# A change to a kernel

A Trainium2 kernel in raw Bass. Each change is traced through the code before it is run; then its result is given, and at the end why.

## The reference

~~~python
import numpy as np
import jax
import jax.numpy as jnp
def _softmax(x, axis=-1):
    return jax.nn.softmax(x, axis=axis)
def _gelu(x):
    return jax.nn.gelu(x, approximate=True)
def _silu(x):
    return jax.nn.silu(x)
def _sigmoid(x):
    return jax.nn.sigmoid(x)
def _layernorm(x, axis=-1, eps=1e-05):
    m = jnp.mean(x, axis=axis, keepdims=True)
    v = jnp.var(x, axis=axis, keepdims=True)
    return (x - m) / jnp.sqrt(v + eps)
def _scatter_add(tgt, idx, src, axis=0):
    return tgt.at[idx].add(src)
def _segment_sum(src, seg, n):
    return jax.ops.segment_sum(src, seg, n)
kernel_name = 'mk_prb_d1_jaxref_r4_488456'
def setup_inputs(seed: int=0):
    np.random.seed(seed)
    _w = jnp.asarray
    def _L0_attn_setup():
        import jax, jax.numpy as jnp
        import numpy as np
        B, L, D = (4, 1024, 256)
        LN_EPS = 1e-05
        SCAN_EPS = 1e-08
        key = jax.random.key(seed)
        ks = jax.random.split(key, 5)
        s = 1.0 / np.sqrt(D)
        return {'X': jax.random.normal(ks[0], (B, L, D), dtype=jnp.float32), 'Wa': jax.random.normal(ks[1], (D, D), dtype=jnp.float32) * s, 'ba': jnp.zeros((D,), dtype=jnp.float32), 'Wb': jax.random.normal(ks[2], (D, D), dtype=jnp.float32) * s, 'bb': jnp.zeros((D,), dtype=jnp.float32), 'Wc': jax.random.normal(ks[3], (D, D), dtype=jnp.float32) * s, 'bc': jnp.zeros((D,), dtype=jnp.float32), 'gamma': jnp.ones((D,), dtype=jnp.float32), 'beta': jnp.zeros((D,), dtype=jnp.float32), 'h0': jax.random.normal(ks[4], (1, D), dtype=jnp.float32)}
    _L0_attn_in = _L0_attn_setup()
    def _L0_ffn_setup():
        import jax, jax.numpy as jnp
        import numpy as np
        EMB = 256
        FF = 4 * EMB
        def _ternary(w):
            scale = jnp.maximum(jnp.mean(jnp.abs(w)), 1e-08)
            w_t = jnp.clip(jnp.round(w / scale), -1.0, 1.0)
            return w + jax.lax.stop_gradient(w_t - w)
        key = jax.random.key(seed)
        kx, k1, k2, kb1, kb2 = jax.random.split(key, 5)
        x = jax.random.normal(kx, (4, 512, EMB), dtype=jnp.float32)
        lim1 = 1.0 / np.sqrt(EMB)
        lim2 = 1.0 / np.sqrt(FF)
        W1 = jax.random.uniform(k1, (FF, EMB), jnp.float32, -lim1, lim1)
        b1 = jax.random.uniform(kb1, (FF,), jnp.float32, -lim1, lim1)
        W2 = jax.random.uniform(k2, (EMB, FF), jnp.float32, -lim2, lim2)
        b2 = jax.random.uniform(kb2, (EMB,), jnp.float32, -lim2, lim2)
        return {'x': x, 'W1': W1, 'b1': b1, 'W2': W2, 'b2': b2}
    _L0_ffn_in = _L0_ffn_setup()
    _d = {'L0_attn_X': _L0_attn_in['X'], 'L0_attn_Wa': _L0_attn_in['Wa'], 'L0_attn_ba': _L0_attn_in['ba'], 'L0_attn_Wb': _L0_attn_in['Wb'], 'L0_attn_bb': _L0_attn_in['bb'], 'L0_attn_Wc': _L0_attn_in['Wc'], 'L0_attn_bc': _L0_attn_in['bc'], 'L0_attn_gamma': _L0_attn_in['gamma'], 'L0_attn_beta': _L0_attn_in['beta'], 'L0_attn_h0': _L0_attn_in['h0'], 'L0_ffn_W1': _L0_ffn_in['W1'], 'L0_ffn_b1': _L0_ffn_in['b1'], 'L0_ffn_W2': _L0_ffn_in['W2'], 'L0_ffn_b2': _L0_ffn_in['b2']}
    _x0 = _d['L0_attn_X']
    _d['L0_attn_X'] = jax.random.normal(jax.random.fold_in(jax.random.key(seed), 1), (4, 1024, 256), dtype=_x0.dtype)
    del _x0
    return _d
def reference(L0_attn_X, L0_attn_Wa, L0_attn_ba, L0_attn_Wb, L0_attn_bb, L0_attn_Wc, L0_attn_bc, L0_attn_gamma, L0_attn_beta, L0_attn_h0, L0_ffn_W1, L0_ffn_b1, L0_ffn_W2, L0_ffn_b2):
    def _L0_attn_ref(X, Wa, ba, Wb, bb, Wc, bc, gamma, beta, h0):
        import jax, jax.numpy as jnp
        import numpy as np
        B, L, D = (4, 1024, 256)
        LN_EPS = 1e-05
        SCAN_EPS = 1e-08
        mu = jnp.mean(X, axis=-1, keepdims=True)
        var = jnp.mean(jnp.square(X - mu), axis=-1, keepdims=True)
        Z = (X - mu) * jax.lax.rsqrt(var + LN_EPS) * gamma + beta
        A = jax.nn.sigmoid(jnp.einsum('bld,ed->ble', Z, Wa) + ba)
        P = jnp.cumprod(A, axis=1)
        Bx = jnp.einsum('bld,ed->ble', Z, Wb) + bb
        S = jnp.cumsum(Bx / (P + SCAN_EPS), axis=1)
        h = P * (h0[:, None, :] + S)
        C = jnp.einsum('bld,ed->ble', Z, Wc) + bc
        return C * h + X
    def _L0_ffn_ref(x, W1, b1, W2, b2):
        import jax, jax.numpy as jnp
        import numpy as np
        EMB = 256
        FF = 4 * EMB
        def _ternary(w):
            scale = jnp.maximum(jnp.mean(jnp.abs(w)), 1e-08)
            w_t = jnp.clip(jnp.round(w / scale), -1.0, 1.0)
            return w + jax.lax.stop_gradient(w_t - w)
        h = jnp.einsum('bsd,fd->bsf', x, _ternary(W1)) + b1
        h = jax.nn.gelu(h, approximate=False)
        out = jnp.einsum('bsf,df->bsd', h, _ternary(W2)) + b2
        return out
    x = L0_attn_X
    xn = _layernorm(x, axis=-1)
    x = x + _L0_attn_ref(xn, L0_attn_Wa, L0_attn_ba, L0_attn_Wb, L0_attn_bb, L0_attn_Wc, L0_attn_bc, L0_attn_gamma, L0_attn_beta, L0_attn_h0) + _L0_ffn_ref(xn, L0_ffn_W1, L0_ffn_b1, L0_ffn_W2, L0_ffn_b2)
    return x
_drawn_inputs = setup_inputs
def setup_inputs(seed=0):
    import zlib
    import numpy as np
    out = dict(_drawn_inputs(seed))
    spreads = {'L0_attn_ba': (0.0, 0.8),
     'L0_attn_bb': (0.0, 2.0),
     'L0_attn_bc': (0.0, 2.0),
     'L0_attn_gamma': (1.0, 0.6),
     'L0_attn_beta': (0.0, 0.8)}
    factors = {'L0_attn_Wa': 8.0,
     'L0_attn_Wb': 8.0,
     'L0_attn_Wc': 8.0,
     'L0_attn_h0': 39.373,
     'L0_ffn_b1': 24.272,
     'L0_ffn_b2': 64.0}
    for name, (base, spread) in spreads.items():
        noise = np.random.default_rng([zlib.crc32(name.encode()), seed]).standard_normal(out[name].shape)
        drawn = base * np.exp(spread * noise) if base else spread * noise
        out[name] = jnp.asarray(drawn.astype(out[name].dtype))
    for name, factor in factors.items():
        out[name] = (out[name] * factor).astype(out[name].dtype)
    return out
~~~

## The kernel

This version passes the check below. Parts that the changes do not touch are left out, as marked.

~~~python
from contextlib import ExitStack
import concourse.bass as bass
from concourse import mybir
P = 128
ALU = mybir.AluOpType
ACT = mybir.ActivationFunctionType
F32 = mybir.dt.float32
F16 = mybir.dt.float16
LN_EPS = 1e-5
SCAN_EPS = 1e-8
TERNARY_EPS = 1e-8
ROW_SCALE = 2.0**10
WEIGHT_SCALE = 2.0**6
PROJ_SCALE = ROW_SCALE * WEIGHT_SCALE
G_BUFFERS = 4
LAST_PIECES = ((0, 4), (4, 2), (6, 2))
ZN_POOL = 4
PIECES = 4
def build(nc, X, Wa, ba, Wb, bb, Wc, bc, gamma, beta, h0, W1, b1, W2, b2, out):
    TILES, L, D = X.shape
    FF = W1.shape[0]
    SUBS = L // P
    KB = D // P
    FB = FF // P
    HALF = L // 2
    NPROJ = 3 * KB
    BN = 6
    assert L == 1024 and KB == 2 and FB == 8 and FF == L and TILES >= 3
    PROJ_BIAS, STATE0, B2, B1 = 0, NPROJ, NPROJ + KB, NPROJ + 2 * KB
    NPAR = B1 + FB
    x_rows = X.rearrange("b (s p) d -> p b s d", p=P)
    out_rows = out.rearrange("b (s p) d -> p b s d", p=P)
    with ExitStack() as ctx:
        def sb(name, shape, dt=F32):
            return ctx.enter_context(nc.sbuf_tensor(name, shape, dt))
        def sem(name):
            return ctx.enter_context(nc.semaphore(name))
        slot = [ctx.enter_context(nc.psum_tensor(f"slot{i}", [P, L], F32)) for i in range(4)]
# ... lines 39 to 47 left out
        state = sb("state", [P, KB, L])
# ... lines 49 to 60 left out
        row_scale = sb("row_scale", [P, SUBS])
        ident = sb("ident", [P, P])
        ident16 = sb("ident16", [P, P], F16)
        averager = sb("averager", [P, P])
        gamma_rows = sb("gamma_rows", [KB, P])
        beta_rows = sb("beta_rows", [P, D])
        beta_terms = sb("beta_terms", [P, NPROJ, D])
        beta_copy = sb("beta_copy", [P, 2, D])
        beta_sums = sb("beta_sums", [P, NPROJ])
        par_rows = sb("par_rows", [NPAR, P])
        par = sb("par", [P, NPAR])
        bias_proj = sb("bias_proj", [P, NPROJ])
        bias_scaled = sb("bias_scaled", [P, NPROJ])
        gamma_scaled = sb("gamma_scaled", [P, KB])
        state0_scaled = sb("state0_scaled", [P, KB])
        w_proj = sb("w_proj", [P, NPROJ, D])
        w_hi = sb("w_hi", [P, KB, NPROJ * P], F16)
        w_lo = sb("w_lo", [P, KB, NPROJ * P], F16)
        w1_rows = g_hi[:, 0:4, :].rearrange("p a b -> p (a b)").bitcast(F32)
        w1_tern = g_lo[:, 0:2, :].rearrange("p a b -> p (a b)")
        w1_below = g_lo[:, 2:4, :].rearrange("p a b -> p (a b)")
        w2_rows = state[:].rearrange("p a b -> p (a b)")
        w2_tern = sb("w2_tern", [P, FF * KB], F16)
        w2_held = sb("w2_held", [P, SUBS * D])
        z_hi_rows, z_lo_rows = (zn[:, i * SUBS // 2:(i + 1) * SUBS // 2, :].rearrange("p s d -> p (s d)").bitcast(F16)
                                for i in range(2))
        x_hi_rows, x_lo_rows = (w2_held[:, i * L:(i + 1) * L].bitcast(F16) for i in range(2))
        magnitudes = gelu[:, 0:2, :].rearrange("p a b -> p (a b)")
        abs_sums = sb("abs_sums", [P, 2])
# ... lines 90 to 124 left out
        w2_ternary_ready = sem("w2_ternary_ready")
# ... lines 126 to 136 left out
        residual_done = sem("residual_done")
# ... lines 138 to 163 left out
        gelu_done = sem("gelu_done")
        g_hi_done = sem("g_hi_done")
        g_lo_done = sem("g_lo_done")
        down_summed = sem("down_summed")
        last_summed = sem("last_summed")
        mixed_done = sem("mixed_done")
        out_turned = sem("out_turned")
        out_done = sem("out_done")
        HALVES = ((0, SUBS // 2), (SUBS // 2, SUBS // 2))
        def last_sums(i, k):
            return slot[k][:, i % 2 * HALF:i % 2 * HALF + LAST_PIECES[i][1] * P]
        def last_rows(i):
            at, col = ((2, 0), (3, 0), (3, HALF))[i]
            return slot[at][:, col:col + LAST_PIECES[i][1] * D]
        block = ctx.enter_context(nc.Block())
        def tile_rows(t, first, n):
            return rows[:, bass.ds(t * (SUBS * D) + first * D, n * D)]
        @block.sync
        def _(sp):
            n = SUBS // PIECES
            for i in range(PIECES):
                sp.dma_start(tile_rows(0, i * n, n).rearrange("p (s d) -> p s d", d=D),
                             x_rows[:, 0, i * n:(i + 1) * n, :]).then_inc(piece_loaded[i], 16)
            for i, w in enumerate((Wa, Wb, Wc)):
                sp.dma_start(w_proj[:, i * KB:(i + 1) * KB, :],
                             w.rearrange("(k p) d -> p k d", p=P)).then_inc(proj_loaded, 16)
            sp.dma_start(w1_rows.rearrange("p (f d) -> p f d", d=D),
                         W1.rearrange("(f p) d -> p f d", p=P)).then_inc(w1_loaded, 16)
            sp.dma_start(w2_rows.rearrange("p (k f) -> p k f", f=FF),
                         W2.rearrange("(k p) f -> p k f", p=P)).then_inc(w2_loaded, 16)
            for at, v in ((PROJ_BIAS, ba), (PROJ_BIAS + KB, bb), (PROJ_BIAS + 2 * KB, bc),
                          (STATE0, h0.rearrange("a d -> (a d)")), (B2, b2), (B1, b1)):
                n = v.shape[0] // P
                sp.dma_start(par_rows[at:at + n, :], v.rearrange("(k p) -> k p", p=P)).then_inc(par_loaded, 16)
            sp.wait_ge(w2_loaded, 16)
            for t in range(1, TILES):
                if t > 1:
                    sp.wait_ge(x_loaded, 16 * (t - 1))
                sp.dma_start(tile_rows(t, 0, SUBS).rearrange("p (s d) -> p s d", d=D),
                             x_rows[:, t]).then_inc(x_loaded, 16)
            def store(t, pieces):
                for i, (s0, n) in enumerate(pieces):
                    sp.wait_ge(out_done, t * 2 + i + 1)
                    sp.dma_start(out_rows[:, t, s0:s0 + n, :], tile_rows(t, s0, n).rearrange("p (s d) -> p s d", d=D)
                                 ).then_inc(out_stored, 16)
            def turn_parts(t):
                sp.wait_ge(read_summed, KB * t + KB)
                for src, dst, made, count, turned in (
                        (z_hi_rows, z_hi, z_hi_made, SUBS * t + SUBS, z_hi_turned),
                        (x_hi_rows, x_hi, x_hi_made, t + 1, x_hi_turned),
                        (z_lo_rows, z_lo, z_lo_made, SUBS * t + SUBS, z_lo_turned),
                        (x_lo_rows, x_lo, x_lo_made, t + 1, x_lo_turned)):
                    sp.wait_ge(made, count)
                    sp.dma_start_transpose(dst[:].rearrange("p s k q -> p (s k) q"), src).then_inc(turned, 16)
            for k in range(KB):
                sp.wait_ge(w2_ternary_ready, 1)
                sp.dma_start_transpose(w2T[:, :, k * P:(k + 1) * P], w2_tern[:, k * FF:(k + 1) * FF]
                                       ).then_inc(w2_turned, 16)
            for t in range(TILES):
                if t >= 1:
                    store(t - 1, HALVES)
                if t < TILES - 1:
                    turn_parts(t)
            store(TILES - 1, LAST_PIECES)
            sp.wait_ge(out_stored, 16 * (2 * (TILES - 1) + len(LAST_PIECES)))
        @block.gpsimd
        def _(pool):
            nc.gpsimd.memset(ident[:], 0.0).then_inc(ident_started, 1)
            pool.wait_ge(ident_started, 1)
            nc.gpsimd.affine_select(out=ident[:], in_=ident[:], compare_op=ALU.not_equal, fill=1.0,
                                    base=0, pattern=[[-1, P]], channel_multiplier=1).then_inc(ident_made, 1)
            nc.gpsimd.memset(minus_half[:], -0.5).then_inc(pool_consts, 1)
            nc.gpsimd.memset(row_scale[:], ROW_SCALE).then_inc(pool_consts, 1)
            nc.gpsimd.memset(averager[:], 1.0 / (FF * D)).then_inc(pool_consts, 1)
            nc.gpsimd.memset(zeros[:], 0.0).then_inc(pool_consts, 1)
            def norm_scalars(g, s0=0, s1=SUBS):
                n = 5 * g
                c = slice(s0, s1)
                pool.wait_ge(moments_done, 4 * g + 4)
                nc.gpsimd.tensor_tensor(rstd[:, c], var_eps[:, c], minus_half[:, c], ALU.pow).then_inc(scalars_done, 1)
                nc.gpsimd.tensor_tensor(rstd_both[:, c], both_eps[:, c], minus_half[:, c],
                                        ALU.pow).then_inc(scalars_done, 1)
                pool.wait_ge(scalars_done, n + 2)
                nc.gpsimd.tensor_tensor(std[:, c], var_eps[:, c], rstd[:, c], ALU.mult).then_inc(scalars_done, 1)
                nc.gpsimd.tensor_tensor(rstd_both[:, c], rstd_both[:, c], row_scale[:, c],
                                        ALU.mult).then_inc(scalars_done, 1)
                pool.wait_ge(scalars_done, n + 4)
                nc.gpsimd.tensor_tensor(rstd_n[:, c], rstd_both[:, c], std[:, c], ALU.mult).then_inc(scalars_done, 1)
            def residuals(t):
                for half in range(2):
                    n = SUBS // 2
                    pool.wait_ge(xn_done, SUBS * t + n * (half + 1))
                    r = tile_rows(t, half * n, n)
                    nc.gpsimd.tensor_tensor(r, r, xn[:, half * n:(half + 1) * n, :].rearrange("p s d -> p (s d)"),
                                            ALU.add).then_inc(residual_done, 1)
            def tile(t, last):
                for f in range(FB):
                    if f == G_BUFFERS and not last:
                        norm_scalars(t + 2)
                    pool.wait_ge(g_hi_done, FB * t + f + 1)
                    nc.gpsimd.tensor_tensor(g_lo[:, f, :], gelu[:, f % G_BUFFERS, :], g_hi[:, f, :],
                                            ALU.subtract).then_inc(g_lo_done, 1)
                if not last:
                    residuals(t + 1)
            pool.wait_ge(pool_consts, 2)
            norm_scalars(0, 0, SUBS // 2)
            norm_scalars(1, SUBS // 2, SUBS)
            pool.wait_ge(scalars_done, 10)
            for s in range(SUBS - ZN_POOL, SUBS):
                pool.wait_ge(xn_done, s + 1)
                nc.gpsimd.tensor_scalar(zn[:, s, :], xn[:, s, :], rstd_n[:, s:s + 1], 1.0,
                                        ALU.mult, ALU.mult).then_inc(zn_pool_done, 1)
            pool.wait_ge(beta_loaded, 16)
            pool.wait_ge(proj_loaded, 16 * 3)
            nc.gpsimd.tensor_tensor(beta_terms[:], w_proj[:], beta_rows[:].unsqueeze(1).broadcast_to([P, NPROJ, D]),
                                    ALU.mult).then_inc(beta_applied, 1)
            residuals(0)
            pool.wait_ge(threshold_ready, 2)
            nc.gpsimd.tensor_scalar(w2_held[:], w2_rows, threshold[:, 1:2], minus_threshold[:, 1:2],
                                    ALU.min, ALU.max).then_inc(w2_held_done, 1)
            pool.wait_ge(w2_held_done, 1)
            nc.gpsimd.tensor_tensor(w2_held[:], w2_rows, w2_held[:], ALU.subtract).then_inc(w2_excess_done, 1)
            tile(0, False)
            with pool.Fori(1, TILES - 1) as t:
                tile(t, False)
            tile(TILES - 1, True)
        @block.scalar
        def _(act):
            act.dma_start(gamma_rows[:], gamma.rearrange("(k p) -> k p", p=P)).then_inc(gamma_loaded, 16)
            act.dma_start(beta_rows[:], beta.rearrange("(a d) -> a d", a=1).broadcast_to([P, D])
                          ).then_inc(beta_loaded, 16)
            act.wait_ge(ident_made, 1)
            nc.scalar.copy(ident16[:], ident[:]).then_inc(ident16_made, 1)
            def high_part(k, turned, hi, done, at, scale):
                act.wait_ge(turned, k + 1)
                nc.scalar.activation(hi[:, :, k, :], slot[at + k][:].rearrange("p (s q) -> p s q", q=P), ACT.Copy,
                                     scale=scale).then_inc(done, 1)
            act.wait_ge(scalars_done, 5)
            for s in range(SUBS - ZN_POOL):
                act.wait_ge(xn_done, s + 1)
                nc.scalar.mul(zn[:, s, :], xn[:, s, :], rstd_n[:, s:s + 1]).then_inc(zn_done, 1)
            act.wait_ge(par_scaled, 1)
            for k in range(KB):
                act.wait_ge(proj_turned, k + 1)
                nc.scalar.activation(w_hi[:, k, :], slot[k][:, 0:NPROJ * P], ACT.Copy,
                                     scale=gamma_scaled[:, k:k + 1]).then_inc(proj_hi, 1)
            def magnitude_sums(m, w, loaded):
                act.wait_ge(loaded, 16)
                if m:
                    act.wait_ge(abs_summed, m)
                nc.scalar.activation(magnitudes, w, ACT.Abs, accum_out=abs_sums[:, m:m + 1]).then_inc(abs_summed, 1)
            magnitude_sums(0, w1_rows, w1_loaded)
# ... lines 316 to 319 left out
            magnitude_sums(1, w2_rows, w2_loaded)
            act.wait_ge(beta_applied, 1)
            for j in range(NPROJ):
                if j >= 2:
                    act.wait_ge(beta_summed, j - 1)
                nc.scalar.activation(beta_copy[:, j % 2, :], beta_terms[:, j, :], ACT.Copy,
                                     accum_out=beta_sums[:, j:j + 1]).then_inc(beta_summed, 1)
            def tile(t, first, last):
                for e in range(KB):
                    if first and e == 1:
                        act.wait_ge(w1_turned, 1)
                        nc.scalar.copy(w1T[:, 0, :], slot[0][:, 0:HALF].bitcast(F16)).then_inc(w1_placed, 1)
                    act.wait_ge(gate_summed, KB * t + e + 1)
                    nc.scalar.activation(decay[:, e, :], slot[2 + e][:], ACT.Sigmoid, bias=bias_proj[:, e:e + 1],
                                         scale=1.0 / PROJ_SCALE).then_inc(gate_done, 1)
                def g_high(f):
                    act.wait_ge(gelu_done, FB * t + f + 1)
                    nc.scalar.copy(g_hi[:, f, :], gelu[:, f % G_BUFFERS, :]).then_inc(g_hi_done, 1)
                for f in range(FB):
                    act.wait_ge(up_summed, FB * t + f + 1)
                    if f >= G_BUFFERS:
                        act.wait_ge(g_lo_done, FB * t + f - G_BUFFERS + 1)
                    nc.scalar.activation(gelu[:, f % G_BUFFERS, :], slot[f % 4][:], ACT.Gelu,
                                         bias=par[:, B1 + f:B1 + f + 1], scale=1.0 / ROW_SCALE).then_inc(gelu_done, 1)
                    if f >= 1:
                        g_high(f - 1)
                g_high(FB - 1)
                if first:
                    act.wait_ge(w2_excess_done, 1)
                    nc.scalar.activation(w2_tern[:], w2_held[:], ACT.Sign).then_inc(w2_ternary_ready, 1)
                if not last:
                    act.wait_ge(scalars_done, 5 * t + 15)
                    for s in range(SUBS):
                        act.wait_ge(xn_done, SUBS * t + SUBS + s + 1)
                        nc.scalar.mul(z_hi_rows[:, s * D:(s + 1) * D], xn[:, s, :], rstd_n[:, s:s + 1]
                                      ).then_inc(z_hi_made, 1)
                    if first:
                        act.wait_ge(w2_ternary_ready, 1)
                    nc.scalar.activation(x_hi_rows, xn[:].rearrange("p s d -> p (s d)"), ACT.Copy,
                                         scale=ROW_SCALE).then_inc(x_hi_made, 1)
            act.wait_ge(bias_ready, 1)
            tile(0, True, False)
            with act.Fori(1, TILES - 1) as t:
                tile(t, False, False)
            tile(TILES - 1, False, True)
        @block.tensor
        def _(pe):
            def turn_norm(k, src, turned, at):
                for s in range(SUBS):
                    mm = nc.tensor.transpose(slot[at + k][:, s * P:(s + 1) * P], src[:, s, k * P:(k + 1) * P], ident[:])
                mm.then_inc(turned, 1)
            def half_subs(half):
                return slice(half * SUBS // 2, (half + 1) * SUBS // 2)
            def project(dst, j, summed, low=None):
                passes = [(w, z, k) for w, z in ((w_hi, z_hi), (w_lo, z_hi), (w_hi, z_lo)) for k in range(KB)]
                for n, (w, z, k) in enumerate(passes):
                    if low is not None and n == 2 * KB:
                        pe.wait_ge(*low)
                    for half in range(2):
                        c = slice(half * HALF, (half + 1) * HALF)
                        mm = nc.tensor.matmul(dst[:, c], w[:, k, j * P:(j + 1) * P], z[:, half_subs(half), k, :],
                                              start=(n == 0), stop=(n == len(passes) - 1))
                mm.then_inc(summed, 1)
# ... lines 383 to 390 left out
            def average_magnitude(m, at):
                pe.wait_ge(abs_summed, m + 1)
                nc.tensor.matmul(slot[at][:, 0:1], averager[:], abs_sums[:, m:m + 1],
                                 start=True, stop=True).then_inc(mean_abs, 1)
            def turn_w1():
                pe.wait_ge(ident16_made, 1)
                pe.wait_ge(ternary_ready, 1)
                turned = slot[0][:].bitcast(F16)
                for k in range(KB):
                    for f in range(FB):
                        mm = nc.tensor.transpose(turned[:, k * FF + f * P:k * FF + (f + 1) * P],
                                                 w1_tern[:, f * D + k * P:f * D + (k + 1) * P], ident16[:])
                mm.then_inc(w1_turned, 1)
# ... lines 404 to 415 left out
            def turn_small():
                pe.wait_ge(z_lo_done, KB)
                pe.wait_ge(par_loaded, 16 * 6)
                nc.tensor.transpose(slot[1][:, HALF:HALF + NPAR], par_rows[:], ident[0:NPAR, 0:NPAR]
                                    ).then_inc(par_turned, 1)
                average_magnitude(1, 1)
            def turn_out(s0, n, mixed, dst):
                pe.wait_ge(mixed_done, mixed)
                for s in range(n):
                    for e in range(KB):
                        mm = nc.tensor.transpose(dst[:, s * D + e * P:s * D + (e + 1) * P],
                                                 state[:, e, (s0 + s) * P:(s0 + s + 1) * P], ident[:])
                mm.then_inc(out_turned, 1)
            def down(t, k, parts, summed):
                for f in range(FB):
                    pe.wait_ge(g_lo_done, FB * t + f + 1)
                    for g in (g_hi, g_lo):
                        for dst, c in parts:
                            mm = nc.tensor.matmul(dst, w2T[:, f, k * P:(k + 1) * P], g[:, f, c],
                                                  start=(f == 0 and g is g_hi), stop=(f == FB - 1 and g is g_lo))
                mm.then_inc(summed, 1)
            def in_halves(dst):
                return [(dst[:, c], c) for c in (slice(0, HALF), slice(HALF, L))]
            def tile(t, first, last):
                for e in range(KB):
                    if first:
                        pe.wait_ge(z_hi_done, KB)
                        pe.wait_ge(x_lo_done, e + 1)
                        project(slot[2 + e], e, gate_summed, low=(z_lo_done, KB))
                    else:
                        pe.wait_ge(z_hi_turned, 16 * t)
                        pe.wait_ge(mixed_done, KB * t - KB + e + 1)
                        project(slot[2 + e], e, gate_summed, low=(z_lo_turned, 16 * t))
                    if first and e == 0:
                        turn_small()
                if first:
                    turn_w1()
                for f in range(FB):
                    if f < 2:
                        if first:
                            pe.wait_ge(w1_placed, 1)
                            pe.wait_ge(w1_rest_placed, 1)
                            pe.wait_ge(par_ready, 1)
                            pe.wait_ge(mean_floored, 2)
                        else:
                            pe.wait_ge(x_hi_turned, 16 * t)
                            pe.wait_ge(x_lo_turned, 16 * t)
                            pe.wait_ge((term_done, read_done)[f], KB * t)
                    elif f < 4:
                        pe.wait_ge(gate_done, KB * t + f - 2 + 1)
                    else:
                        pe.wait_ge(gelu_done, FB * t + f - 4 + 1)
                    dst = slot[f % 4]
                    for k in range(KB):
                        for n, xs in enumerate((x_hi, x_lo)):
                            for half in range(2):
                                c = slice(half * HALF, (half + 1) * HALF)
                                mm = nc.tensor.matmul(dst[:, c], w1T[:, k, f * P:(f + 1) * P], xs[:, half_subs(half), k, :],
                                                      start=(k == 0 and n == 0), stop=(k == KB - 1 and n == 1))
                    mm.then_inc(up_summed, 1)
                if not first:
                    for half in range(2):
                        pe.wait_ge(gelu_done, FB * t + 5 + half)
                        turn_out(*HALVES[half], KB * t, slot[half])
                pe.wait_ge(gelu_done, FB * t + 7)
                project(slot[2], KB, in_summed)
                pe.wait_ge(gelu_done, FB * t + 8)
                project(slot[3], 2 * KB, read_summed)
                if not first:
                    pe.wait_ge(out_done, 2 * t - 1)
                project(slot[0], KB + 1, in_summed)
                if not first:
                    pe.wait_ge(out_done, 2 * t)
                project(slot[1], 2 * KB + 1, read_summed)
                if not last:
                    if first:
                        pe.wait_ge(w2_turned, 16 * KB)
                    pe.wait_ge(term_done, KB * t + 1)
                    down(t, 0, in_halves(slot[2]), down_summed)
                    pe.wait_ge(read_done, KB * t + 1)
                    down(t, 1, in_halves(slot[3]), down_summed)
# ... lines 497 to 501 left out
            def turn_piece(i):
                turn_out(*LAST_PIECES[i], KB * t + KB * (i + 1), last_rows(i))
# ... lines 504 to 512 left out
        def _(dve):
            def statistics(t):
                dve.wait_ge(x_loaded, 16 * t)
                for s in range(SUBS):
                    nc.vector.bn_stats(bn[:, s, :], tile_rows(t, s, 1)).then_inc(bn_done, 1)
            ALL = slice(0, SUBS)
            def sums(g, c=ALL):
                dve.wait_ge(bn_done, SUBS * g if c == ALL else c.stop)
                nc.vector.tensor_tensor(mean_gap[:, c], bn[:, c, 1], bn[:, c, 4], ALU.subtract).then_inc(halves_done, 1)
                nc.vector.tensor_tensor(mean_sum[:, c], bn[:, c, 1], bn[:, c, 4], ALU.add).then_inc(halves_done, 1)
                nc.vector.tensor_tensor(square_sum[:, c], bn[:, c, 2], bn[:, c, 5], ALU.add).then_inc(halves_done, 1)
            def means(g, c=ALL):
                dve.wait_ge(halves_done, 4 * g + 1)
                nc.vector.scalar_tensor_tensor(gap_square[:, c], mean_gap[:, c], 0.25, mean_gap[:, c],
                                               ALU.mult, ALU.mult).then_inc(halves_done, 1)
                dve.wait_ge(halves_done, 4 * g + 2)
                nc.vector.tensor_scalar(mean[:, c], mean_sum[:, c], 0.5, None, ALU.mult).then_inc(moments_done, 1)
            def variances(g, c=ALL):
                dve.wait_ge(halves_done, 4 * g + 4)
                nc.vector.scalar_tensor_tensor(var[:, c], square_sum[:, c], 1.0 / D, gap_square[:, c],
                                               ALU.mult, ALU.add).then_inc(moments_done, 1)
            def variances_eps(g, c=ALL):
                dve.wait_ge(moments_done, 4 * g + 2)
                nc.vector.tensor_scalar(var_eps[:, c], var[:, c], LN_EPS, None, ALU.add).then_inc(moments_done, 1)
            def variances_both_eps(g, c=ALL):
                dve.wait_ge(moments_done, 4 * g + 3)
                nc.vector.scalar_tensor_tensor(both_eps[:, c], var_eps[:, c], LN_EPS, var[:, c],
                                               ALU.mult, ALU.add).then_inc(moments_done, 1)
            def first_norm(g, t, s0=0, s1=SUBS):
                dve.wait_ge(scalars_done, 5 * g + 1)
                for s in range(s0, s1):
                    nc.vector.tensor_scalar(xn[:, s, :], tile_rows(t, s, 1), mean[:, s:s + 1], rstd[:, s:s + 1],
                                            ALU.subtract, ALU.mult).then_inc(xn_done, 1)
            def low_part(k, hi_done, hi, lo, done, at, scale):
                dve.wait_ge(hi_done, k + 1)
                nc.vector.scalar_tensor_tensor(lo[:, :, k, :], slot[at + k][:].rearrange("p (s q) -> p s q", q=P),
                                               scale, hi[:, :, k, :], ALU.mult, ALU.subtract).then_inc(done, 1)
# ... lines 550 to 565 left out
            def thresholds(m, at):
                dve.wait_ge(mean_abs, m + 1)
                nc.vector.tensor_scalar(threshold[:, m:m + 1], slot[at][:, 0:1], TERNARY_EPS, 0.5,
                                        ALU.max, ALU.mult).then_inc(mean_floored, 1)
                dve.wait_ge(mean_floored, m + 1)
                nc.vector.tensor_scalar(minus_threshold[:, m:m + 1], threshold[:, m:m + 1], -1.0, None,
                                        ALU.mult).then_inc(threshold_ready, 1)
# ... lines 573 to 584 left out
            nc.vector.scalar_tensor_tensor(w1_tern, w1_rows, threshold[:, 0:1], w1_below,
                                           ALU.is_gt, ALU.subtract).then_inc(ternary_ready, 1)
            dve.wait_ge(beta_summed, NPROJ)
            dve.wait_ge(par_ready, 1)
            nc.vector.tensor_tensor(bias_proj[:], beta_sums[:], par[:, PROJ_BIAS:PROJ_BIAS + NPROJ],
                                    ALU.add).then_inc(bias_summed, 1)
            nc.vector.tensor_scalar(state0_scaled[:], par[:, STATE0:STATE0 + KB], 1.0 / PROJ_SCALE, None,
                                    ALU.mult).then_inc(par_scaled, 1)
# ... lines 593 to 595 left out
            def decay_product(t, e):
                dve.wait_ge(gate_done, KB * t + e + 1)
                nc.vector.tensor_tensor_scan(decay[:, e, :], decay[:, e, :], zeros[:], 1.0,
                                             ALU.mult, ALU.add).then_inc(decay_done, 1)
            def shift_decay(t, e):
                dve.wait_ge(decay_done, KB * t + e + 1)
                nc.vector.tensor_scalar(inverse[:, e, :], decay[:, e, :], SCAN_EPS, PROJ_SCALE * PROJ_SCALE,
                                        ALU.add, ALU.mult).then_inc(shifted_done, 1)
            def invert_decay(t, e):
                dve.wait_ge(shifted_done, KB * t + e + 1)
                nc.vector.reciprocal(inverse[:, e, :], inverse[:, e, :]).then_inc(inverse_done, 1)
            dve.wait_ge(w1_turned, 1)
            nc.vector.tensor_copy(w1T[:, 1, :], slot[0][:, HALF:L].bitcast(F16)).then_inc(w1_rest_placed, 1)
            decay_product(0, 0)
            def finish_rows(t, i, s0, n, turned):
                dve.wait_ge(out_turned, 2 * t + i + 1)
                r = tile_rows(t, s0, n)
                nc.vector.tensor_tensor(r, turned, r, ALU.add).then_inc(out_done, 1)
            def tile(t, first, last):
                if not last and not first:
                    statistics(t + 1)
                n = KB * t
                in_slot, read_slot = (2, 0), (3, 1)
                if not first:
# ... lines 620 to 637 left out
                    variances_both_eps(t + 2)
                invert_decay(t, 1)
                if not last:
                    dve.wait_ge(residual_done, 2 * t + 2)
                    first_norm(t + 2, t + 1)
                if not first:
                    for half in range(2):
                        finish_rows(t - 1, half, *HALVES[half], slot[half][:])
                for e in range(KB):
                    dve.wait_ge(inverse_done, n + e + 1)
                    dve.wait_ge(in_summed, n + e + 1)
                    nc.vector.scalar_tensor_tensor(state[:, e, :], slot[in_slot[e]][:],
                                                   bias_scaled[:, KB + e:KB + e + 1], inverse[:, e, :],
                                                   ALU.add, ALU.mult).then_inc(term_done, 1)
                    dve.wait_ge(term_done, n + e + 1)
                    nc.vector.tensor_tensor_scan(state[:, e, :], state[:, e, :], zeros[:], 0.0,
                                                 ALU.add, ALU.add).then_inc(sum_done, 1)
                    dve.wait_ge(sum_done, n + e + 1)
                    nc.vector.scalar_tensor_tensor(state[:, e, :], state[:, e, :], state0_scaled[:, e:e + 1],
                                                   decay[:, e, :], ALU.add, ALU.mult).then_inc(state_done, 1)
                    dve.wait_ge(state_done, n + e + 1)
                    dve.wait_ge(read_summed, n + e + 1)
                    nc.vector.scalar_tensor_tensor(state[:, e, :], slot[read_slot[e]][:],
                                                   bias_scaled[:, 2 * KB + e:2 * KB + e + 1], state[:, e, :],
                                                   ALU.add, ALU.mult).then_inc(read_done, 1)
                if not last:
                    for s in range(SUBS):
# ... lines 665 to 668 left out
                    dve.wait_ge(read_done, n + KB)
                    mix(0, slot[2][:], slice(0, L), down_summed, n + 1)
                    dve.wait_ge(x_hi_made, t + 1)
                    nc.vector.scalar_tensor_tensor(x_lo_rows, xn[:].rearrange("p s d -> p (s d)"), ROW_SCALE,
                                                   x_hi_rows, ALU.mult, ALU.subtract).then_inc(x_lo_made, 1)
                    mix(1, slot[3][:], slice(0, L), down_summed, n + 2)
            def mix(e, src, c, summed, count):
                dve.wait_ge(summed, count)
                nc.vector.scalar_tensor_tensor(state[:, e, c], src, par[:, B2 + e:B2 + e + 1],
                                               state[:, e, c], ALU.add, ALU.add).then_inc(mixed_done, 1)
            tile(0, True, False)
            with dve.Fori(1, TILES - 1) as t:
                tile(t, False, False)
            t = TILES - 1
            tile(t, False, True)
            dve.wait_ge(read_done, KB * t + KB)
            for i, (s0, n) in enumerate(LAST_PIECES):
                for e in range(KB):
                    mix(e, last_sums(i, e), slice(s0 * P, (s0 + n) * P), last_summed, KB * i + e + 1)
                    if i >= 1 and e == 0:
                        finish_rows(t, i - 1, *LAST_PIECES[i - 1], last_rows(i - 1))
            i = len(LAST_PIECES) - 1
            finish_rows(t, i, *LAST_PIECES[i], last_rows(i))
_INS = ["L0_attn_X", "L0_attn_Wa", "L0_attn_ba", "L0_attn_Wb", "L0_attn_bb", "L0_attn_Wc", "L0_attn_bc",
        "L0_attn_gamma", "L0_attn_beta", "L0_attn_h0", "L0_ffn_W1", "L0_ffn_b1", "L0_ffn_W2", "L0_ffn_b2"]
def kernel(**inputs):
    import numpy as _np
    import concourse.bacc as _bacc
    from concourse import mybir as _mybir
    from concourse.bass_utils import run_bass_kernel_spmd as _run
    nc = _bacc.Bacc("TRN2", target_bir_lowering=False, num_devices=1)
    arrays, args = {}, []
    for name in _INS:
        a = _np.ascontiguousarray(inputs[name])
        arrays[f"in_{name}_dram"] = a
        args.append(nc.dram_tensor(f"in_{name}_dram", a.shape, _mybir.dt.from_np(a.dtype), kind="ExternalInput").ap())
    shape = inputs["L0_attn_X"].shape
    args.append(nc.dram_tensor("out_dram", shape, _mybir.dt.float32, kind="ExternalOutput").ap())
    build(nc, *args)
    r = _run(nc, [arrays], core_ids=[0])
    return r.results[0]["out_dram"]
~~~

## The check

Each version is built for the chip and then run in the instruction-level simulator with its race detector on. The run must end, and the outputs must be finite and agree with the reference within bounds. A version can fail by a data race, a semaphore race, a deadlock, NaN or inf, wrong values, a read of memory that it has not written, or a refusal by the build. The simulator fills memory that was never written with NaN and refuses most reads of bytes that still belong to an earlier tile.

## Change 1, to the kernel above

~~~diff
--- before.py
+++ after.py
@@ -6,6 +6,7 @@
 ACT = mybir.ActivationFunctionType
 F32 = mybir.dt.float32
 F16 = mybir.dt.float16
+U16 = mybir.dt.uint16
 LN_EPS = 1e-5
 SCAN_EPS = 1e-8
 TERNARY_EPS = 1e-8
@@ -25,7 +26,7 @@
     HALF = L // 2
     NPROJ = 3 * KB
     BN = 6
-    assert L == 1024 and KB == 2 and FB == 8 and FF == L and TILES >= 3
+    assert L == 1024 and KB == 2 and FB == 8 and D == 2 * P and FF == L and TILES >= 3
     PROJ_BIAS, STATE0, B2, B1 = 0, NPROJ, NPROJ + KB, NPROJ + 2 * KB
     NPAR = B1 + FB
     x_rows = X.rearrange("b (s p) d -> p b s d", p=P)
@@ -64,7 +65,6 @@
         averager = sb("averager", [P, P])
         gamma_rows = sb("gamma_rows", [KB, P])
         beta_rows = sb("beta_rows", [P, D])
-        beta_terms = sb("beta_terms", [P, NPROJ, D])
         beta_copy = sb("beta_copy", [P, 2, D])
         beta_sums = sb("beta_sums", [P, NPROJ])
         par_rows = sb("par_rows", [NPAR, P])
@@ -73,14 +73,19 @@
         bias_scaled = sb("bias_scaled", [P, NPROJ])
         gamma_scaled = sb("gamma_scaled", [P, KB])
         state0_scaled = sb("state0_scaled", [P, KB])
-        w_proj = sb("w_proj", [P, NPROJ, D])
+        shared = sb("shared", [P, 4 * L])
+        w_proj, beta_terms = (shared[:, i * NPROJ * D:(i + 1) * NPROJ * D].rearrange("p (j d) -> p j d", d=D)
+                              for i in range(2))
+        w2_tern = shared[:, 2 * NPROJ * D:].bitcast(F16)
+        out_halves = shared[:, 0:KB * L].bitcast(F16).rearrange("p (h e l) -> p h e l", h=2, e=KB)
+        out_words = shared[:, 0:SUBS * D]
+        turned_halves = shared[:, KB * L:].bitcast(F16).rearrange("p (h s e q) -> p h s e q", h=2, s=SUBS, e=KB)
         w_hi = sb("w_hi", [P, KB, NPROJ * P], F16)
         w_lo = sb("w_lo", [P, KB, NPROJ * P], F16)
         w1_rows = g_hi[:, 0:4, :].rearrange("p a b -> p (a b)").bitcast(F32)
         w1_tern = g_lo[:, 0:2, :].rearrange("p a b -> p (a b)")
         w1_below = g_lo[:, 2:4, :].rearrange("p a b -> p (a b)")
         w2_rows = state[:].rearrange("p a b -> p (a b)")
-        w2_tern = sb("w2_tern", [P, FF * KB], F16)
         w2_held = sb("w2_held", [P, SUBS * D])
         z_hi_rows, z_lo_rows = (zn[:, i * SUBS // 2:(i + 1) * SUBS // 2, :].rearrange("p s d -> p (s d)").bitcast(F16)
                                 for i in range(2))
@@ -167,14 +172,21 @@
         down_summed = sem("down_summed")
         last_summed = sem("last_summed")
         mixed_done = sem("mixed_done")
+        halved0_done = sem("halved0_done")
+        halved1_done = sem("halved1_done")
+        halves_turned = sem("halves_turned")
+        joined_done = sem("joined_done")
         out_turned = sem("out_turned")
         out_done = sem("out_done")
+        last_done = sem("last_done")
         HALVES = ((0, SUBS // 2), (SUBS // 2, SUBS // 2))
         def last_sums(i, k):
             return slot[k][:, i % 2 * HALF:i % 2 * HALF + LAST_PIECES[i][1] * P]
         def last_rows(i):
             at, col = ((2, 0), (3, 0), (3, HALF))[i]
             return slot[at][:, col:col + LAST_PIECES[i][1] * D]
+        def half_words(words, h):
+            return words.bitcast(U16).rearrange("p (n h) -> p n h", h=2)[:, :, h]
         block = ctx.enter_context(nc.Block())
         def tile_rows(t, first, n):
             return rows[:, bass.ds(t * (SUBS * D) + first * D, n * D)]
@@ -201,9 +213,20 @@
                     sp.wait_ge(x_loaded, 16 * (t - 1))
                 sp.dma_start(tile_rows(t, 0, SUBS).rearrange("p (s d) -> p s d", d=D),
                              x_rows[:, t]).then_inc(x_loaded, 16)
+            def turn_halves(t):
+                if t >= 1:
+                    sp.wait_ge(joined_done, 2 * t)
+                for e, made in enumerate((halved0_done, halved1_done)):
+                    sp.wait_ge(made, 2 * t + 2)
+                    for h in range(2):
+                        sp.dma_start_transpose(turned_halves[:, h, :, e, :], out_halves[:, h, e, :]
+                                               ).then_inc(halves_turned, 16)
             def store(t, pieces):
                 for i, (s0, n) in enumerate(pieces):
-                    sp.wait_ge(out_done, t * 2 + i + 1)
+                    if t < TILES - 1:
+                        sp.wait_ge(out_done, t * 2 + i + 1)
+                    else:
+                        sp.wait_ge(last_done, i + 1)
                     sp.dma_start(out_rows[:, t, s0:s0 + n, :], tile_rows(t, s0, n).rearrange("p (s d) -> p s d", d=D)
                                  ).then_inc(out_stored, 16)
             def turn_parts(t):
@@ -221,9 +244,11 @@
                                        ).then_inc(w2_turned, 16)
             for t in range(TILES):
                 if t >= 1:
-                    store(t - 1, HALVES)
+                    turn_halves(t - 1)
                 if t < TILES - 1:
                     turn_parts(t)
+                if t >= 1:
+                    store(t - 1, HALVES)
             store(TILES - 1, LAST_PIECES)
             sp.wait_ge(out_stored, 16 * (2 * (TILES - 1) + len(LAST_PIECES)))
         @block.gpsimd
@@ -256,7 +281,13 @@
                     r = tile_rows(t, half * n, n)
                     nc.gpsimd.tensor_tensor(r, r, xn[:, half * n:(half + 1) * n, :].rearrange("p s d -> p (s d)"),
                                             ALU.add).then_inc(residual_done, 1)
-            def tile(t, last):
+            def finish_rows(t):
+                for half, (s0, n) in enumerate(HALVES):
+                    r = tile_rows(t, s0, n)
+                    pool.wait_ge(joined_done, 2 * t + 2)
+                    pool.wait_ge(residual_done, 2 * t + half + 1)
+                    nc.gpsimd.tensor_tensor(r, r, out_words[:, s0 * D:(s0 + n) * D], ALU.add).then_inc(out_done, 1)
+            def tile(t, first, last):
                 for f in range(FB):
                     if f == G_BUFFERS and not last:
                         norm_scalars(t + 2)
@@ -265,6 +296,8 @@
                                             ALU.subtract).then_inc(g_lo_done, 1)
                 if not last:
                     residuals(t + 1)
+                if not first:
+                    finish_rows(t - 1)
             pool.wait_ge(pool_consts, 2)
             norm_scalars(0, 0, SUBS // 2)
             norm_scalars(1, SUBS // 2, SUBS)
@@ -275,7 +308,7 @@
                                         ALU.mult, ALU.mult).then_inc(zn_pool_done, 1)
             pool.wait_ge(beta_loaded, 16)
             pool.wait_ge(proj_loaded, 16 * 3)
-            nc.gpsimd.tensor_tensor(beta_terms[:], w_proj[:], beta_rows[:].unsqueeze(1).broadcast_to([P, NPROJ, D]),
+            nc.gpsimd.tensor_tensor(beta_terms, w_proj, beta_rows[:].unsqueeze(1).broadcast_to([P, NPROJ, D]),
                                     ALU.mult).then_inc(beta_applied, 1)
             residuals(0)
             pool.wait_ge(threshold_ready, 2)
@@ -283,10 +316,10 @@
                                     ALU.min, ALU.max).then_inc(w2_held_done, 1)
             pool.wait_ge(w2_held_done, 1)
             nc.gpsimd.tensor_tensor(w2_held[:], w2_rows, w2_held[:], ALU.subtract).then_inc(w2_excess_done, 1)
-            tile(0, False)
+            tile(0, True, False)
             with pool.Fori(1, TILES - 1) as t:
-                tile(t, False)
-            tile(TILES - 1, True)
+                tile(t, False, False)
+            tile(TILES - 1, False, True)
         @block.scalar
         def _(act):
             act.dma_start(gamma_rows[:], gamma.rearrange("(k p) -> k p", p=P)).then_inc(gamma_loaded, 16)
@@ -346,7 +379,7 @@
                 g_high(FB - 1)
                 if first:
                     act.wait_ge(w2_excess_done, 1)
-                    nc.scalar.activation(w2_tern[:], w2_held[:], ACT.Sign).then_inc(w2_ternary_ready, 1)
+                    nc.scalar.activation(w2_tern, w2_held[:], ACT.Sign).then_inc(w2_ternary_ready, 1)
                 if not last:
                     act.wait_ge(scalars_done, 5 * t + 15)
                     for s in range(SUBS):
@@ -357,6 +390,18 @@
                         act.wait_ge(w2_ternary_ready, 1)
                     nc.scalar.activation(x_hi_rows, xn[:].rearrange("p s d -> p (s d)"), ACT.Copy,
                                          scale=ROW_SCALE).then_inc(x_hi_made, 1)
+                if not first:
+                    act.wait_ge(halves_turned, 64 * t)
+                    for h in range(2):
+                        nc.scalar.copy(half_words(out_words, h), turned_halves[:, h].rearrange("p s e q -> p (s e q)")
+                                       .bitcast(U16)).then_inc(joined_done, 1)
+                if not last:
+                    if not first:
+                        act.wait_ge(out_done, 2 * t)
+                    act.wait_ge(mixed_done, KB * t + 1)
+                    for h in range(2):
+                        nc.scalar.copy(out_halves[:, h, 0, :].bitcast(U16), half_words(state[:, 0, :], h)
+                                       ).then_inc(halved0_done, 1)
             act.wait_ge(bias_ready, 1)
             tile(0, True, False)
             with act.Fori(1, TILES - 1) as t:
@@ -473,19 +518,11 @@
                                 mm = nc.tensor.matmul(dst[:, c], w1T[:, k, f * P:(f + 1) * P], xs[:, half_subs(half), k, :],
                                                       start=(k == 0 and n == 0), stop=(k == KB - 1 and n == 1))
                     mm.then_inc(up_summed, 1)
-                if not first:
-                    for half in range(2):
-                        pe.wait_ge(gelu_done, FB * t + 5 + half)
-                        turn_out(*HALVES[half], KB * t, slot[half])
                 pe.wait_ge(gelu_done, FB * t + 7)
                 project(slot[2], KB, in_summed)
                 pe.wait_ge(gelu_done, FB * t + 8)
                 project(slot[3], 2 * KB, read_summed)
-                if not first:
-                    pe.wait_ge(out_done, 2 * t - 1)
                 project(slot[0], KB + 1, in_summed)
-                if not first:
-                    pe.wait_ge(out_done, 2 * t)
                 project(slot[1], 2 * KB + 1, read_summed)
                 if not last:
                     if first:
@@ -607,10 +644,10 @@
             dve.wait_ge(w1_turned, 1)
             nc.vector.tensor_copy(w1T[:, 1, :], slot[0][:, HALF:L].bitcast(F16)).then_inc(w1_rest_placed, 1)
             decay_product(0, 0)
-            def finish_rows(t, i, s0, n, turned):
-                dve.wait_ge(out_turned, 2 * t + i + 1)
-                r = tile_rows(t, s0, n)
-                nc.vector.tensor_tensor(r, turned, r, ALU.add).then_inc(out_done, 1)
+            def finish_rows(t, i):
+                dve.wait_ge(out_turned, i + 1)
+                r = tile_rows(t, *LAST_PIECES[i])
+                nc.vector.tensor_tensor(r, last_rows(i), r, ALU.add).then_inc(last_done, 1)
             def tile(t, first, last):
                 if not last and not first:
                     statistics(t + 1)
@@ -641,8 +678,7 @@
                     dve.wait_ge(residual_done, 2 * t + 2)
                     first_norm(t + 2, t + 1)
                 if not first:
-                    for half in range(2):
-                        finish_rows(t - 1, half, *HALVES[half], slot[half][:])
+                    dve.wait_ge(halved0_done, 2 * t)
                 for e in range(KB):
                     dve.wait_ge(inverse_done, n + e + 1)
                     dve.wait_ge(in_summed, n + e + 1)
@@ -672,6 +708,12 @@
                     nc.vector.scalar_tensor_tensor(x_lo_rows, xn[:].rearrange("p s d -> p (s d)"), ROW_SCALE,
                                                    x_hi_rows, ALU.mult, ALU.subtract).then_inc(x_lo_made, 1)
                     mix(1, slot[3][:], slice(0, L), down_summed, n + 2)
+                    if not first:
+                        dve.wait_ge(out_done, 2 * t)
+                    dve.wait_ge(mixed_done, n + 2)
+                    for h in range(2):
+                        nc.vector.tensor_copy(out_halves[:, h, 1, :].bitcast(U16), half_words(state[:, 1, :], h)
+                                              ).then_inc(halved1_done, 1)
             def mix(e, src, c, summed, count):
                 dve.wait_ge(summed, count)
                 nc.vector.scalar_tensor_tensor(state[:, e, c], src, par[:, B2 + e:B2 + e + 1],
@@ -686,9 +728,9 @@
                 for e in range(KB):
                     mix(e, last_sums(i, e), slice(s0 * P, (s0 + n) * P), last_summed, KB * i + e + 1)
                     if i >= 1 and e == 0:
-                        finish_rows(t, i - 1, *LAST_PIECES[i - 1], last_rows(i - 1))
+                        finish_rows(t, i - 1)
             i = len(LAST_PIECES) - 1
-            finish_rows(t, i, *LAST_PIECES[i], last_rows(i))
+            finish_rows(t, i)
 _INS = ["L0_attn_X", "L0_attn_Wa", "L0_attn_ba", "L0_attn_Wb", "L0_attn_bb", "L0_attn_Wc", "L0_attn_bc",
         "L0_attn_gamma", "L0_attn_beta", "L0_attn_h0", "L0_ffn_W1", "L0_ffn_b1", "L0_ffn_W2", "L0_ffn_b2"]
 def kernel(**inputs):
~~~

### Trace

1. Hunks in order.
 - `U16` is added, and the assert gains `D == 2 * P`.
 - `beta_terms`, `w_proj` and `w2_tern` leave their own tensors and become views of `shared` [128, 4096] fp32. New views `out_halves`, `out_words` and `turned_halves` are added.
 - Semaphores `halved0_done`, `halved1_done`, `halves_turned`, `joined_done`, `last_done` and the helper `half_words` are new.
 - SP: `turn_halves` is added, `store` moves behind `turn_parts`, and the last tile waits on `last_done`.
 - Pool: `finish_rows(t - 1)` runs at the end of each tile but the first.
 - ACT: a join from `turned_halves` to `out_words`, then a split of `state[:, 0, :]`.
 - PE: `turn_out` into slots 0 and 1, and both `out_done` waits, are removed for ordinary tiles.
 - DVE: ordinary `finish_rows` becomes a wait on `halved0_done`; a split of `state[:, 1, :]` is added; last pieces count on `last_done`.

2. Space. `w_proj` 6 KiB, `beta_terms` 6 KiB and `w2_tern` 4 KiB per partition are removed, and `shared` is 16 KiB. Growth is zero.

3. Map of `shared` in words: `w_proj` 0–1535, `beta_terms` 1536–3071, `w2_tern` 3072–4095 (2048 fp16 = `FF * KB`). `out_halves` and `out_words` both take 0–2047; `turned_halves` takes 2048–4095. In `out_halves`, (h0,e0) is 0–511, (h0,e1) 512–1023, (h1,e0) 1024–1535, (h1,e1) 1536–2047.

4. Does the first split overwrite live setup data? ACT has already waited `proj_turned` for both k, `beta_applied` 1, and made the beta sums. DVE has waited `beta_summed` at `NPROJ`, which carries Pool's reads of `w_proj` too, and PE results issued after the weight turns. Words 0–2047 are dead before either writer arrives.

5. Can `turned_halves` overwrite `w2_tern` while its DMA transposes still read it? SP itself does not wait `w2_turned`. It does wait `halved0_done` 2, which follows `mixed_done` 1, which follows `down_summed` 1, and PE waited `w2_turned, 16 * KB` before that `down`. Both full counts are therefore in, closing this indirectly.

6. Layout. State is [d in block, e, l]. Each transpose takes `out_halves[:, h, e, :]`, 128×1024 of 2-byte elements, into [128, 8, 128] with step 256 between blocks, the same shape and step as the existing `w2T[:, :, k * P:(k + 1) * P]` transpose. The result is [l in sub, s, e, q], so flattening gives `s*256 + e*128 + q`, matching `turn_out`'s `s * D + e * P`. Offsets are multiples of 256 bytes within `shared`. Low and high halves go back to the h they came from.

7. Are bits kept by the engine copies? Both sides are viewed as `U16`. The Trainium skill's ScalarE page gives fp32 internal compute, and its VectorE page says integers are exact below 2^24; 0–65535 survives. All operands are SBUF, so the narrow PSUM-write rule does not apply.

8. Does a NaN appear? The transposes view the data as fp16. High halves would need an fp32 exponent of at least 248 to look like fp16 inf, so they do not. Low halves hold arbitrary mantissa bits, and about 1 in 32 looks like an fp16 inf or NaN. The DMA moves bits and no arithmetic is done under that dtype; the readers use `U16`. The stored values stay finite. Only a checker that inspects typed DMA data would object, and the Trainium skill does not say. This stays an open risk.

9. Counts, with TILES = 4. Each `turn_halves` makes four DMAs, so 64. ACT tile 1 waits 64, tile 2 waits 128, tile 3 waits 192; the totals match. Could tile t's DMAs fill the earlier count? `turn_halves(t)` first waits `joined_done` 2t, produced after ACT passed 64t, so no later increment is in flight.

10. Reuse of `out_words`. ACT tile 1 joins after all four transposes have finished reading `out_halves`. Pool `finish_rows(0)` waits `joined_done` 2 and residual 1, 2. ACT and DVE each wait `out_done` 2 before splitting tile 1 over the same words. Tile 2 repeats with 4. Tile 3 joins (6), Pool adds (`out_done` 6), and there is no further split.

11. Deadlock? SP t=1: `turn_halves(0)` needs the splits of tile 0, then `turn_parts(1)` needs z and x parts of ACT and DVE tile 1, then `store(0)` needs `out_done` 2. ACT makes `z_hi_rows` and `x_hi_rows` before its join, so nothing in `turn_parts(1)` waits for the store. DVE waits `out_done` 2 only after making `x_lo` and both mixes. Pool reaches `finish_rows(0)` after `norm_scalars(3)` and `residuals(2)`, both fed by earlier DVE tile 1 work. Had the store remained ahead of `turn_parts`, it would still need only ACT's join and Pool's `finish_rows(0)` behind it. No cycle shows.

12. Removed PE waits. Slot 0 was last read by gelu f=4 and slot 1 by f=5; `gelu_done` FB*t+8 precedes both projections. The old `out_done` waits guarded only the removed transposes.

13. State reuse. `state[:, 0, :]` is protected by `halved0_done, 2 * t`. `state[:, 1, :]` is read by DVE's own split and overwritten a tile later by DVE. That is write-after-read on one engine; the Trainium skill makes VectorE strict FIFO and describes a next operation held until the pipe empties, with its stale-read warning about read-after-write. Many waited instructions lie between. The split's read-after-write on mix 1 has `dve.wait_ge(mixed_done, n + 2)`.

14. Last tile. `out_turned` now counts only pieces, and `finish_rows(t, i)` waits i+1; SP waits `last_done` i+1. The PE ending is partly left out (lines 497–501 and 504–512), so any unseen wait there is not judged.

15. Pool's add into `rows` is SBUF only, with residual completion waited for. Final `out_stored` count is 16 × 9, unchanged.

16. Weighing: no race, missing count or cycle was found. The riskiest new access is the `turned_halves` transpose over `w2_tern`, closed by `pe.wait_ge(w2_turned, 16 * KB)` through `mixed_done`. The remaining doubt is fp16-typed raw halves in the DMA. The forecast is a pass.

Verdict before the run: it passes the check (chance of passing: 69 in 100).

### Result

The version produced NaN or inf.

~~~text
NonfiniteError: shared has 4029 nan elements, 3.073883056640625%
~~~

## Trying a fix

Step 8 found it. The 4029 NaNs in `shared` are 3.0739 percent of 131072, that is 128×1024: one transpose operand. Only a low half fits that share. Both views need a 2-byte integer type; the remaining fp16 transposes carry genuine fp16 numbers.

~~~diff
--- before.py
+++ after.py
@@ -78,7 +78,7 @@
                               for i in range(2))
         w2_tern = shared[:, 2 * NPROJ * D:].bitcast(F16)
-        out_halves = shared[:, 0:KB * L].bitcast(F16).rearrange("p (h e l) -> p h e l", h=2, e=KB)
+        out_halves = shared[:, 0:KB * L].bitcast(U16).rearrange("p (h e l) -> p h e l", h=2, e=KB)
         out_words = shared[:, 0:SUBS * D]
-        turned_halves = shared[:, KB * L:].bitcast(F16).rearrange("p (h s e q) -> p h s e q", h=2, s=SUBS, e=KB)
+        turned_halves = shared[:, KB * L:].bitcast(U16).rearrange("p (h s e q) -> p h s e q", h=2, s=SUBS, e=KB)
         w_hi = sb("w_hi", [P, KB, NPROJ * P], F16)
         w_lo = sb("w_lo", [P, KB, NPROJ * P], F16)
~~~

With `U16` on both sides, a transpose moves integers, so no bit pattern in it counts as NaN. Element size, offsets, counts and space stay as they were, and the readers' `.bitcast(U16)` calls become idle. The main risk is a build that refuses uint16, since the Trainium skill's DMA page names bf16 and fp16 for transposes; a fault later in the join could also show. A pass is more likely. Chance of passing: 80 in 100.

The patched version passed the check.

The run confirms that the fp16 views set off the stop and that the build takes a uint16 transpose; the patched version was not run on a chip. The patch only quiets the check: the DMAs move the same bytes in the same order, nothing is given up, and no other printed place needs mending. "the remaining fp16 transposes carry genuine fp16 numbers" is a guess for `z_lo_rows`, whose writes are likely among the left-out lines.

## Why change 1 failed

The deciding rule comes from the message and the check's "NaN or inf": a NaN in a typed operand that a DMA reads stops the run, although the joined words would be finite. A low half reads as an fp16 NaN when its five exponent bits are all ones and its fraction is non-zero: 1/32 × 1023/1024 = 3.12 % of patterns.

Before the change, PE transposed `state` as fp32, so no raw half was viewed as fp16.

Only the checker appears to object. The Trainium skill's DMA page allows a cast only on SWDGE, and both sides here were fp16 on SP.

The trace in hindsight. Step 8 reached the spot and left it: it wrote "Only a checker that inspects typed DMA data would object" and kept "an open risk". Step 16 still forecast a pass.

The forecast bet that the simulator judges only stored fp32 results, although step 8 had named the other case. The check lists "NaN or inf" as a failure besides its demand that the outputs be finite, and `.bitcast(F16)` on both transpose operands was printed. With so many low halves in each `h` = 0 transpose, thousands of such patterns were nearly certain, so this was no remote risk.

The readers' `U16` views, which step 8 leaned on, cover the engine copies but not the DMA between them. Step 7's argument is sound for those copies and says nothing about the transposes.

The message says nothing against the orderings and counts of steps 9 to 13, and the patched version passes without touching those lines.

To carry over. When a change moves raw bits, such as the 16-bit halves of fp32 words, under a floating-point view, ask whether any of them can read as NaN in that type, because this simulator stops on such a NaN even in a DMA operand. An integer view of the same element size avoids the stop. Check the dtype of the view at the DMA, not only at the copies before and after it.
